# A change to a kernel

A Trainium2 kernel in raw Bass. Each change is traced through the code before it is run; then its result is given, and at the end why.

## The inputs

From the reference program:

~~~python
kernel_name = 'mk_seq_postln_d1_jaxref_r8_859f54'
~~~

The reference program's inputs, by name, type and shape:

~~~text
L0_attn_x: float32 [1, 2048, 128]
L0_attn_Wqkv: float32 [1536, 128]
L0_attn_Wo: float32 [128, 512]
L0_ffn_ln_g: float32 [128]
L0_ffn_ln_b: float32 [128]
L0_ffn_aw1: float32 [128, 512]
L0_ffn_ab1: float32 [512]
L0_ffn_aw2: float32 [512, 128]
L0_ffn_ab2: float32 [128]
L0_ffn_gate_w: float32 [128, 6]
L0_ffn_gate_b: float32 [6]
L0_ffn_ew1: float32 [6, 128, 256]
L0_ffn_eb1: float32 [6, 256]
L0_ffn_ew2: float32 [6, 256, 128]
L0_ffn_eb2: float32 [6, 128]
L0_ffn_gens: float32 [4, 128, 128]
L0_ffn_gc_w: float32 [256, 1]
L0_ffn_gc_b: float32 [1]
~~~

## The kernel

This version passes the check below. Parts that the changes do not touch are left out, as marked.

~~~python
from contextlib import ExitStack
import concourse.bass as bass
from concourse import mybir
F32 = mybir.dt.float32
F32R = mybir.dt.float32r
BF16 = mybir.dt.bfloat16
I32 = mybir.dt.int32
ALU = mybir.AluOpType
ACT = mybir.ActivationFunctionType
AX = mybir.AxisListType
P = 128
T = 2048
E = 128
H = 8
D = 64
CH = 512
NC = T // CH
NT = T // P
TPC = CH // P
NEG = -1e30
LEAD = 22
PAIRS = [2 * (c + 1) for c in range(NC)]
PAIR0 = [sum(PAIRS[:c]) for c in range(NC + 1)]
NP = PAIR0[NC]
UNIT0 = [sum(TPC * (b + 1) for b in range(c)) for c in range(NC + 1)]
NU = UNIT0[NC]
EPS = 1e-5
NA = 4
NX = 6
NXB = 2
NB = NA + NX * NXB
N_SMALL = 9
N_VEC = 5 + NB
NROT = 4
SQUARINGS = 10
HALF = NROT // 2
EARLY = 5
CHOOSE = 12
CHOOSE_TANH = 9
LOGIT_BANK = (5, 7)
EARLY_FEATURES = 3
LAG = 3
RING = 4
NORM_STEPS = (3, 5, 5, 12)
LAYER1 = [P * j if j < NA else 2 * NA * P + P * (j - NA) for j in range(NB)]
LAYER2 = [NA * P + P * j if j < NA else 2 * NA * P + NX * NXB * P + P * (j - NA) for j in range(NB)]
W_COLS = 2 * NB * P
W_PARTS = 8
TURN_AT = {1: 5, 3: 6, 5: 7, 7: 8, 9: 9, 11: 10}
SQUARE_AT = {2: 5, 4: 6, 6: 7, 8: 8, 10: 9}
PRODUCT_AT = {12: 0, 13: 1, 14: 2}
FIRST_TANH_AT = 1
FIRST_WEIGHTS_AT = 3
FEATURES_AT = {0: 2, 2: 3}
LOW_AT = {1: 2, 3: 3}
LOGITS_AT, CHOOSE_AT = 4, 5
CHOOSE_STEPS = (5, 4, 0, 4)
WEIGHTS_AT = {10: 2, 12: 3}
WEIGHTS_LOW_AT = {11: 2, 13: 3}
T_ABEL, T_SPLIT, T_ROTATE, T_NONABEL, T_GATE, T_TANH, T_MIX, T_TURN, T_NORM = 1, 3, 5, 6, 7, 8, 9, 11, 12
def ln_steps(n):
    return 3 * n + 13
def chunk_of(starts, n):
    return max(c for c in range(NC) if starts[c] <= n)
def at(g, per, local):
    i, offset = g
    return i * (2 * per) + (offset * per + local)
def plus(g, n):
    return (g[0], g[1] + n)
def index(g):
    return g[0] * 2 + g[1]
def wait(eng, sem, value):
    if not isinstance(value, int) or value > 0:
        eng.wait_ge(sem, value)
PROJECT = {0: (0, 1), 6: (1, 1), 10: (2, 1), 16: (3, 1)}
OUTPUT = {5: (3, -1), 7: (0, 0), 12: (1, 0), 19: (2, 0)}
V_HIGH, V_LOW = 15, (16, 18)
DONE = {PAIR0[c + 1] + 2: (c, 0) for c in range(NC)}
def due(table, p, after, h):
    for slot, (c, ahead) in table.items():
        if (slot + after) % NP == p:
            of = h + ahead - (slot + after) // NP
            if 0 <= of < H:
                return [(c, of)]
    return []
def units(p, h):
    for n in (2 * p + LEAD, 2 * p + LEAD + 1):
        of, u = (h, n) if n < NU else (h + 1, n - NU)
        if 0 <= of < H:
            yield of, u
def unit_place(u):
    c = chunk_of(UNIT0, u)
    r, j = divmod(u - UNIT0[c], c + 1)
    return c, r, j, (CH if j < c else P * (r + 1))
def q_place(h, c):
    return (c + h % 2 if c == NC - 1 else c) * CH
def attention(nc, acc, ident, pos, qk, v_all, x, w_qkv, w_o, pe2, load_early):
    with ExitStack() as ctx:
        def sb(name, shape, dt=F32):
            return ctx.enter_context(nc.sbuf_tensor(name, shape, dt))
        def psum(name, shape, dt=F32):
            return ctx.enter_context(nc.psum_tensor(name, shape, dt))
        def sem(name):
            return ctx.enter_context(nc.semaphore(name))
# ... lines 105 to 109 left out
        wol = sb("wol", [P, H, E], F32R)
        v1 = sb("v1", [P, 2, NT, 2 * D], F32R)
        v2 = sb("v2", [P, 2, NT, D], F32R)
        q1 = sb("q1", [P, T + CH], F32R)
        q2 = sb("q2", [P, T + CH], F32R)
# ... lines 115 to 129 left out
        qk_hi, qk_lo = qk[:, 0, :], qk[:, 1, :]
        sums = slice(D, P)
        x_tok = probs[:].rearrange("p b j q -> p (b j q)").rearrange("p (n e) -> p n e", e=E)
        wq_raw = acc[:, 0:12 * P].rearrange("p (n e) -> p n e", n=12)
        wo_raw = v_all[:, 0, :, :].rearrange("p t d -> p (t d)").rearrange("p (h r d) -> p h r d", h=H, r=2)
        scores = psum("scores", [P, 2, 2, CH])
        o_ps = psum("o_ps", [P, CH])
        max_ps = psum("max_ps", [P, 2, CH])
        side_ps = psum("side_ps", [P, CH])
        names = """loaded_w_qkv loaded_w_o loaded_x loaded_positions identity_made masks_made ones_beside_v_made
            rows_beside_qk_made sum_cleared maxima_cleared setup_turned setup_high_ready setup_low_ready v_projected
            v_copied v_high_ready v_low_ready qk_projected qk_positioned qk_high_ready qk_low_ready
            max_operands_moved score_operands_moved max_scores_ready tile_max_ready row_max_ready row_max_turned
            max_row_moved scores_ready probs_ready probs_high_ready probs_low_ready pv_done
            head_out_high_ready head_out_low_ready sums_turned sums_inverted inverse_turned
            output_projected output_scaled output_added""".split()
        S = {n: sem(n) for n in names}
        block = ctx.enter_context(nc.Block())
        def group(n, hi):
            if n < 3:
                if n == 2:
                    return wvh if hi else wvl
                return (wth if hi else wtl)[:, 4 * n:4 * (n + 1), :, :].rearrange("p h s d -> p (h s d)")
            if n < 7:
                return (xh if hi else xl)[:, (n - 3) * CH:(n - 2) * CH]
            return (woh if hi else wol)[:, 4 * (n - 7):4 * (n - 6), :].rearrange("p h e -> p (h e)")
        def high(n):
            return group(n, True)
        GROUPS = 3 + 4 + 2
        @block.sync
        def _(sp):
            w_rows = w_qkv.rearrange("(h s d) e -> s d h e", h=H, s=3)
            for s in range(2):
                sp.dma_start(wq_raw[s * D:(s + 1) * D, 0:H, :], w_rows[s]).then_inc(S["loaded_w_qkv"], 16)
            v_rows = w_rows[2].rearrange("d (n r) e -> r d n e", r=2)
            for r in range(2):
                sp.dma_start(wq_raw[r * D:(r + 1) * D, H:H + H // 2, :], v_rows[r]).then_inc(S["loaded_w_qkv"], 16)
            sp.dma_start(x_tok, x.rearrange("b (n p) e -> p (b n) e", p=P)).then_inc(S["loaded_x"], 16)
            for r in range(2):
                sp.dma_start(wo_raw[:, :, r, :], w_o.rearrange("e (h d) -> e h d", d=D)).then_inc(S["loaded_w_o"], 16)
            sp.dma_start(pos[:], pe2).then_inc(S["loaded_positions"], 16)
            def move(out, src, signal):
                sp.dma_start(out.bitcast(F32), src.bitcast(F32)).then_inc(S[signal], 16)
            def section(h):
                for p in range(NP):
                    for c, of in due(PROJECT, p, 1, h):
                        ks = slice(c * CH, (c + 1) * CH)
                        qs = slice(q_place(of, c), q_place(of, c) + CH)
                        if of == 1 and c == 0:
                            sp.wait_ge(S["v_projected"], NT)
                        sp.wait_ge(S["qk_high_ready"], of * NC + c + 1)
                        move(k1[0:D, of % 2, ks], qk_hi[D:P, :], "max_operands_moved")
                        move(k1[D:P, of % 2, ks], qk_hi[D:P, :], "max_operands_moved")
                        if c < NC - 1:
                            wait(sp, S["scores_ready"], (of - 1) * NP + PAIR0[c + 1])
                        else:
                            wait(sp, S["scores_ready"], (of - 2) * NP + PAIR0[c + 1])
                        move(q1[0:D, qs], qk_hi[0:D, :], "max_operands_moved")
                        sp.wait_ge(S["qk_low_ready"], of * NC + c + 1)
                        move(q1[D:P, qs], qk_lo[0:D, :], "max_operands_moved")
                        move(q2[0:D, qs], qk_hi[0:D, :], "score_operands_moved")
                        move(k2[0:D, of % 2, ks], qk_lo[D:P, :], "score_operands_moved")
                    for of, u in units(p, h):
                        c = chunk_of(UNIT0, u)
                        if u + 1 == UNIT0[c + 1]:
                            sp.wait_ge(S["row_max_turned"], of * NC + c + 1)
                            row = q2[D:D + 1, q_place(of, c):q_place(of, c) + CH].rearrange("o (r a j) -> o r a j", r=TPC, a=TPC)
                            for a in range(TPC):
                                move(row[:, :, a, :], m_turn[32 * a:32 * a + TPC, :], "max_row_moved")
# ... lines 199 to 203 left out
            sp.wait_ge(S["score_operands_moved"], 32 * H * NC)
            sp.wait_ge(S["v_low_ready"], 2 * H)
            load_early(sp)
        @block.gpsimd
        def _(pool):
# ... lines 209 to 217 left out
            pool.affine_select(out=mask_kq[:], in_=mask_kq[:], compare_op=ALU.is_ge, fill=NEG, base=-P,
                               pattern=[[1, 2 * P]], channel_multiplier=-1).then_inc(S["masks_made"], 1)
            pool.wait_ge(S["masks_made"], 4)
            pool.memset(q2[D:P, :].bitcast(F32), 0.0).then_inc(S["rows_beside_qk_made"], 1)
            pool.memset(k2[D:P, :, :].bitcast(F32), 0.0).then_inc(S["rows_beside_qk_made"], 1)
            pool.wait_ge(S["rows_beside_qk_made"], 2)
            pool.memset(k2[D:D + 1, :, :].bitcast(F32), 1.0).then_inc(S["rows_beside_qk_made"], 1)
            pool.wait_ge(S["rows_beside_qk_made"], 3)
            for b in range(2):
                pool.memset(v1[:, b, :, D:2 * D].bitcast(F32), 1.0).then_inc(S["ones_beside_v_made"], 1)
            pool.wait_ge(S["sum_cleared"], 1)
            def section(h):
                for p in range(NP):
                    if 0 <= h < H:
                        n = h * NP + p
                        c = chunk_of(PAIR0, p)
                        lo = CH // 2 if p == PAIR0[c + 1] - 1 else 0
                        wait(pool, S["probs_high_ready"], n + 1)
                        wait(pool, S["pv_done"], n - 1)
                        pool.tensor_tensor(probs_l[:, p % 2, :, lo:CH], probs[:, p % 2, :, lo:CH],
                                           probs_h[:, n % 3, :, lo:CH], ALU.subtract).then_inc(S["probs_low_ready"], 1)
                    for c, of in due(OUTPUT, p, 0, h):
                        qs = slice(c * CH, (c + 1) * CH)
                        pool.wait_ge(S["output_scaled"], of * NC + c + 1)
                        wait(pool, S["output_added"], of * NC + c)
                        pool.tensor_tensor(acc[:, qs], acc[:, qs], scaled[:], ALU.add).then_inc(S["output_added"], 1)
            for h in range(H + 1):
                section(h)
        @block.scalar
        def _(act):
            for n in range(GROUPS):
                act.wait_ge(S["setup_turned"], n + 1)
                act.activation(high(n), scores[:, n % 4 // 2, n % 2, :], ACT.Copy).then_inc(S["setup_high_ready"], 1)
            def section(h):
                for p in range(NP):
                    for c, of in due(DONE, p, 0, h):
                        act.wait_ge(S["pv_done"], of * NP + PAIR0[c + 1])
                        wait(act, S["output_projected"], of * NC + c - 1)
                        act.activation(oh[0:D, c % 2, :], o_ps[0:D, :], ACT.Copy).then_inc(S["head_out_high_ready"], 1)
                    for c, of in due(PROJECT, p, 1, h):
                        n = of * NC + c
                        act.wait_ge(S["qk_positioned"], n + 1)
                        wait(act, S["max_operands_moved"], 64 * n)
                        wait(act, S["score_operands_moved"], 32 * n)
                        act.activation(qk_hi, side_ps[:], ACT.Copy).then_inc(S["qk_high_ready"], 1)
                    if 0 <= h < H:
                        n = h * NP + p
                        c = chunk_of(PAIR0, p)
                        lo = CH // 2 if p == PAIR0[c + 1] - 1 else 0
                        act.wait_ge(S["scores_ready"], n + 1)
                        wait(act, S["probs_low_ready"], n - 1)
                        act.activation(probs[:, p % 2, :, lo:CH], scores[:, p % 2, :, lo:CH], ACT.Exp,
                                       scale=D ** -0.5).then_inc(S["probs_ready"], 1)
                        wait(act, S["pv_done"], n - 2)
                        act.activation(probs_h[:, n % 3, :, lo:CH], scores[:, p % 2, :, lo:CH], ACT.Exp,
                                       scale=D ** -0.5).then_inc(S["probs_high_ready"], 1)
                    if h < 0 and p < NT:
                        act.wait_ge(S["v_projected"], p + 1)
                        act.activation(v_all[:, :, p, :], scores[:, p % 4 // 2, p % 2, :].rearrange("p (h d) -> p h d", h=H),
                                       ACT.Copy).then_inc(S["v_copied"], 1)
                    if p == V_HIGH and 0 <= h + 1 < H:
                        wait(act, S["pv_done"], h * NP)
                        act.wait_ge(S["v_copied"], NT)
                        act.activation(v1[:, (h + 1) % 2, :, 0:D], v_all[:, h + 1, :, :], ACT.Copy).then_inc(S["v_high_ready"], 1)
            for h in range(-1, H + 1):
                section(h)
        @block.vector
        def _(dve):
            for n in range(GROUPS):
                dve.wait_ge(S["setup_high_ready"], n + 1)
                dve.tensor_tensor(group(n, False), scores[:, n % 4 // 2, n % 2, :], high(n), ALU.subtract).then_inc(S["setup_low_ready"], 1)
            dve.memset(acc[:], 0.0).then_inc(S["sum_cleared"], 1)
            dve.memset(m_max[:], 0.0).then_inc(S["maxima_cleared"], 1)
            dve.wait_ge(S["maxima_cleared"], 1)
            def section(h):
                for p in range(NP):
                    for c, of in due(DONE, p, 0, h):
                        n = of * NC + c
                        wait(dve, S["output_scaled"], n - 1)
                        dve.wait_ge(S["pv_done"], of * NP + PAIR0[c + 1])
                        dve.transpose(l_rows[sums, c % 2, :], o_ps[sums, :]).then_inc(S["sums_turned"], 1)
                        dve.wait_ge(S["head_out_high_ready"], n + 1)
                        wait(dve, S["output_projected"], n - 1)
                        dve.tensor_tensor(oh[D:P, c % 2, :], o_ps[0:D, :], oh[0:D, c % 2, :], ALU.subtract).then_inc(S["head_out_low_ready"], 1)
                    for c, of in due(PROJECT, p, 1, h):
                        n = of * NC + c
                        dve.wait_ge(S["qk_high_ready"], n + 1)
                        wait(dve, S["max_operands_moved"], 64 * n)
                        wait(dve, S["score_operands_moved"], 32 * n)
                        dve.tensor_tensor(qk_lo, side_ps[:], qk_hi, ALU.subtract).then_inc(S["qk_low_ready"], 1)
                    for c, of in due(DONE, p, 1, h):
                        n = of * NC + c
                        dve.wait_ge(S["sums_turned"], n + 1)
                        wait(dve, S["inverse_turned"], n)
                        for rows in (slice(0, D), sums):
                            dve.reciprocal(l_inv[rows, :], l_rows[sums, c % 2, :].rearrange("p (b j) -> p b j", j=32)[:, :, 0]).then_inc(S["sums_inverted"], 1)
                        dve.wait_ge(S["sums_inverted"], 2 * (n + 1))
                        dve.transpose(l_rows[:, c % 2, :].rearrange("p (b j) -> p b j", j=32),
                                      l_inv[:].unsqueeze(2).to_broadcast([P, CH // 32, 32])).then_inc(S["inverse_turned"], 1)
                    for of, u in units(p, h):
                        c, r, j, width = unit_place(u)
                        if u == UNIT0[c]:
                            wait(dve, S["row_max_ready"], of * NC + c)
                        dve.wait_ge(S["max_scores_ready"], of * NU + u + 1)
                        dve.tensor_reduce(m_part[:, r, j:j + 1], max_ps[:, u % 2, 0:width], AX.X, ALU.max).then_inc(S["tile_max_ready"], 1)
                        if u + 1 == UNIT0[c + 1]:
                            n = of * NC + c
                            dve.wait_ge(S["tile_max_ready"], of * NU + u + 1)
                            wait(dve, S["row_max_turned"], n)
                            dve.tensor_reduce(m_max[:, 0:TPC], m_part[:, :, 0:c + 1], AX.X, ALU.max, negate=True).then_inc(S["row_max_ready"], 1)
                            dve.wait_ge(S["row_max_ready"], n + 1)
                            wait(dve, S["max_row_moved"], 64 * n)
                            dve.transpose(m_turn[:], m_max[:]).then_inc(S["row_max_turned"], 1)
                    for c, of in due(OUTPUT, p, 0, h):
                        n = of * NC + c
                        dve.wait_ge(S["output_projected"], n + 1)
                        dve.wait_ge(S["inverse_turned"], n + 1)
                        wait(dve, S["output_added"], n)
                        dve.tensor_tensor(scaled[:], side_ps[:], l_rows[:, c % 2, :], ALU.mult).then_inc(S["output_scaled"], 1)
                    for c, of in due(PROJECT, p, 0, h):
                        dve.wait_ge(S["qk_projected"], of * NC + c + 1)
                        dve.tensor_tensor(side_ps[:], side_ps[:], pos[:, c * CH:(c + 1) * CH], ALU.add).then_inc(S["qk_positioned"], 1)
                    if p in V_LOW and 0 <= h + 1 < H:
                        b, part = (h + 1) % 2, V_LOW.index(p)
                        ts = slice(part * NT // 2, (part + 1) * NT // 2)
                        dve.wait_ge(S["v_high_ready"], h + 2)
                        dve.tensor_tensor(v2[:, b, ts, :], v_all[:, h + 1, ts, :], v1[:, b, ts, 0:D], ALU.subtract).then_inc(S["v_low_ready"], 1)
            dve.wait_ge(S["loaded_positions"], 16)
            for h in range(-1, H + 1):
                section(h)
        @block.tensor
        def _(pe):
            pe.wait_ge(S["identity_made"], 2)
            for n in range(GROUPS):
                if n >= 4:
                    pe.wait_ge(S["setup_low_ready"], n - 3)
                if n == 0:
                    pe.wait_ge(S["loaded_w_qkv"], 64)
                if n == 3:
# ... lines 357 to 368 left out
            def project_v(n):
                if n == 0:
                    pe.wait_ge(S["setup_low_ready"], GROUPS)
                if n >= 4:
                    pe.wait_ge(S["v_copied"], n - 3)
                ts = slice(n * P, (n + 1) * P)
                for k, (a, w) in enumerate(((xh, wvh), (xh, wvl), (xl, wvh))):
                    last = pe.matmul(scores[:, n % 4 // 2, n % 2, :], a[:, ts], w, start=(k == 0), stop=(k == 2))
                last.then_inc(S["v_projected"], 1)
            def project(h, c):
                xs = slice(c * CH, (c + 1) * CH)
                for k, (w, a) in enumerate(((wth, xh), (wth, xl), (wtl, xh))):
                    last = pe.matmul(side_ps[:], w[:, h, :, :].rearrange("p s d -> p (s d)"), a[:, xs], start=(k == 0), stop=(k == 2))
                last.then_inc(S["qk_projected"], 1)
            def maximum(h, u):
                c, r, j, width = unit_place(u)
                if u == UNIT0[c]:
                    pe.wait_ge(S["max_operands_moved"], 64 * (h * NC + c + 1))
                wait(pe, S["tile_max_ready"], h * NU + u - 1)
                n = max(width, 2 * P)
                ks = slice(j * CH, j * CH + n)
                tile = q_place(h, c) + r * P
                last = pe.matmul(max_ps[:, u % 2, 0:n], q1[:, tile:tile + P], k1[:, h % 2, ks], start=True, stop=(j < c))
                if j == c:
                    last = pe.matmul(max_ps[:, u % 2, width - P:width], mask_kq[:, P:2 * P], ident_b[:], start=False, stop=True)
                last.then_inc(S["max_scores_ready"], 1)
            def output(h, c):
                pe.wait_ge(S["head_out_low_ready"], h * NC + c + 1)
                for part, w in enumerate((woh, wol)):
                    last = pe.matmul(side_ps[:], w[:, h, :], oh[:, c % 2, :], start=(part == 0), stop=(part == 1))
                last.then_inc(S["output_projected"], 1)
            def score_pair(h, p):
                c = chunk_of(PAIR0, p)
                b = h % 2
                if p == PAIR0[c]:
                    pe.wait_ge(S["max_row_moved"], 64 * (h * NC + c + 1))
                    pe.wait_ge(S["score_operands_moved"], 32 * (h * NC + c + 1))
                wait(pe, S["probs_high_ready"], h * NP + p - 1)
                for j in range(2):
                    kb = 2 * (p - PAIR0[c]) + j
                    diag = kb - TPC * c
                    lo = P * min(diag, 2) if diag > 0 else 0
                    ks = slice(kb * P, (kb + 1) * P)
                    qs = slice(q_place(h, c) + lo, q_place(h, c) + CH)
                    into = scores[:, p % 2, j, lo:CH]
                    pe.matmul(into, k1[:, b, ks], q1[:, qs], start=True, stop=False)
                    last = pe.matmul(into, k2[:, b, ks], q2[:, qs], start=False, stop=(diag < 0))
                    if diag >= 0:
                        m0 = 0 if diag == 3 else P
                        last = pe.matmul(scores[:, p % 2, j, (diag + 1) * P - (2 * P - m0):(diag + 1) * P], ident_b[:],
                                         mask_kq[:, m0:2 * P], start=False, stop=True)
                last.then_inc(S["scores_ready"], 1)
            def pv_pair(h, p):
                n = h * NP + p
                c = chunk_of(PAIR0, p)
                pe.wait_ge(S["probs_low_ready"], n + 1)
                if p == PAIR0[c]:
                    if p == 0:
                        pe.wait_ge(S["v_low_ready"], 2 * (h + 1))
                    wait(pe, S["sums_turned"], h * NC + c)
                    wait(pe, S["head_out_low_ready"], h * NC + c)
                for j in range(2):
                    kb = 2 * (p - PAIR0[c]) + j
                    diag = kb - TPC * c
                    lo = P * min(diag, 2) if diag > 0 else 0
                    hi_v = v1[:, h % 2, kb, :]
                    lo_v = v2[:, h % 2, kb, :]
                    for k, (v, rows, pr) in enumerate(((hi_v, P, probs_h[:, n % 3, j, lo:CH]),
                                                       (lo_v, D, probs_h[:, n % 3, j, lo:CH]),
                                                       (hi_v, P, probs_l[:, p % 2, j, lo:CH]))):
                        last = pe.matmul(o_ps[0:rows, lo:CH], v, pr, start=(p == PAIR0[c] and j == 0 and k == 0),
                                         stop=(p == PAIR0[c + 1] - 1 and j == 1 and k == 2))
                last.then_inc(S["pv_done"], 1)
            side = []
            def side_bank(evacuated, value):
                if side:
                    pe.wait_ge(S[side[0][0]], side[0][1])
                side[:] = [(evacuated, value)]
            def section(h):
                for p in range(NP):
                    if 0 <= h < H:
                        score_pair(h, p)
                    for of, u in units(p, h):
                        maximum(of, u)
                    for c, of in due(OUTPUT, p, 0, h):
                        side_bank("output_scaled", of * NC + c + 1)
                        output(of, c)
                    for c, of in due(PROJECT, p, 0, h):
                        side_bank("qk_low_ready", of * NC + c + 1)
                        project(of, c)
                    if h < 0 and p < NT:
                        project_v(p)
                    if p >= 2 and 0 <= h < H:
                        pv_pair(h, p - 2)
                    if p < 2 and h > 0:
                        pv_pair(h - 1, NP - 2 + p)
            pe.wait_ge(S["masks_made"], 4)
            section(-1)
            pe.wait_ge(S["ones_beside_v_made"], 2)
            pe.wait_ge(S["rows_beside_qk_made"], 3)
            for h in range(H + 1):
                section(h)
def layer_norm(dve, sem, base, src, dst, buf, n):
    stats, mean_var, s, pause = buf
    var, half, guess, t, bits = (s[:, i, 0:n] for i in range(5))
    if not isinstance(base, int) or base > 0:
        dve.wait_ge(sem, base)
    for i in range(n):
        dve.bn_stats(stats[:, i, :], src[:, i, :]).then_inc(sem, 1)
        yield
    dve.wait_ge(sem, base + n)
    dve.memset(pause, 0.0).then_inc(sem, 1)
    yield
    base = base + 1
    for i in range(n):
        dve.bn_aggr(mean_var[:, i, :], stats[:, i, :]).then_inc(sem, 1)
        yield
    dve.wait_ge(sem, base + 2 * n)
    dve.tensor_scalar(var, mean_var[:, 0:n, 1], EPS, None, ALU.add).then_inc(sem, 1)
    yield
    base = base + 2 * n
    dve.wait_ge(sem, base + 1)
    dve.tensor_scalar(bits.bitcast(I32), var.bitcast(I32), 1, None, ALU.logical_shift_right).then_inc(sem, 1)
    yield
    dve.wait_ge(sem, base + 2)
    dve.tensor_scalar(guess.bitcast(I32), bits.bitcast(I32), -1, 0x5F3759DF, ALU.mult, ALU.add).then_inc(sem, 1)
    yield
    for k in range(3):
        dve.wait_ge(sem, base + 3 + 3 * k)
        dve.tensor_tensor(t, guess, guess, ALU.mult).then_inc(sem, 1)
        yield
        dve.wait_ge(sem, base + 4 + 3 * k)
        dve.scalar_tensor_tensor(half, var, -0.5, t, ALU.mult, ALU.mult).then_inc(sem, 1)
        yield
        dve.wait_ge(sem, base + 5 + 3 * k)
        dve.scalar_tensor_tensor(guess, half, 1.5, guess, ALU.add, ALU.mult).then_inc(sem, 1)
        yield
    dve.wait_ge(sem, base + 12)
    for i in range(n):
        dve.tensor_scalar(dst[:, i, :], src[:, i, :], mean_var[:, i, 0:1], guess[:, i:i + 1],
                          ALU.subtract, ALU.mult).then_inc(sem, 1)
        yield
class Early:
    def __init__(self, pos, qk, v_all, sems):
        self.x_in = pos[:].rearrange("p (n e) -> p n e", e=E)
        self.gens = qk[:, 0, :].bitcast(F32).rearrange("p (r j) -> p r j", r=NROT)
        small = qk[:, 1, :].bitcast(F32)
        self.vec_rows = small[0:N_VEC, 0:P]
        self.gw, self.gb, self.gcb = small[:, P:P + NX], small[:, P + NX:P + 2 * NX], small[:, P + 2 * NX:P + 2 * NX + 1]
        free = v_all[:].rearrange("p h t d -> p (h t d)")
        self.w_raw = free[:, 0:W_COLS]
        self.n2, self.y2 = (free[:, a:a + T].rearrange("p (n e) -> p n e", e=E) for a in (W_COLS, W_COLS + T))
        self.sems = sems
    def load(self, sp, x, ln_g, ln_b, aw1, ab1, aw2, ab2, gate_w, gate_b, ew1, eb1, ew2, eb2, gens, gc_w, gc_b):
        S = self.sems
        def row(a, n=1):
            return self.vec_rows[a:a + n, :]
# ... lines 526 to 535 left out
        A, X = NA * P, NX * NXB * P
# ... lines 537 to 541 left out
def feed_forward(nc, early, acc, ident, eb2, out):
    with ExitStack() as ctx:
        def sb(name, shape, dt=F32):
            return ctx.enter_context(nc.sbuf_tensor(name, shape, dt))
        def sem(name):
            return ctx.enter_context(nc.semaphore(name))
# ... lines 548 to 581 left out
        before = sb("before", [P, NX, NX])
# ... lines 583 to 604 left out
        ps = ctx.enter_context(nc.psum_tensor("ps_ffn", [P, 8, CH], F32))
# ... lines 606 to 617 left out
        S = {n: sem("ffn_" + n) for n in names}
        S.update(early.sems)
        block = ctx.enter_context(nc.Block())
        def tiles(h):
            return slice(h * NT // 2, (h + 1) * NT // 2)
        def half(h):
            return slice(HALF * h, HALF * (h + 1))
        def product(h):
            return ps[:, 6 + h, 0:HALF * P].rearrange("p (r j) -> p r j", r=HALF)
        def turn_bank(h):
            return ps[:, 6 + h, HALF * P:2 * HALF * P].rearrange("p (r j) -> p r j", r=HALF)
        @block.sync
        def _(sp):
            sp.wait_ge(S["eb2_cleared"], 1)
            for row in (0, 32):
                sp.dma_start(eb2_rows[row:row + NX, :], eb2).then_inc(S["loaded_eb2"], 16)
            o_v = out.rearrange("b (n p) e -> p (b n) e", p=P)
            for c in range(NC):
                sp.wait_ge(S["last_norm_steps"], ln_steps(TPC) * (c + 1))
                sp.dma_start(o_v[:, TPC * c:TPC * (c + 1), :], y2[:, TPC * c:TPC * (c + 1), :]).then_inc(S["output_stored"], 16)
            sp.wait_ge(S["output_stored"], 16 * NC)
        PART = W_COLS // W_PARTS
        @block.gpsimd
        def _(pool):
# ... lines 642 to 658 left out
            for k in range(W_PARTS):
                cols = slice(k * PART, (k + 1) * PART)
                pool.wait_ge(S["weights_high_ready"], k + 1)
                pool.tensor_tensor(w_lo[:, cols], w_raw[:, cols], w_hi[:, cols], ALU.subtract).then_inc(S["weights_low_ready"], 1)
            def section(c, first=False):
                for j in range(NB):
                    if first and j + 1 == min(PRODUCT_AT):
                        pool.wait_ge(S["squared_exponential_taken"], 2 * SQUARINGS)
                        pool.tensor_tensor(e_last[:], e_sum[:, NROT - 1, :], ident[:], ALU.add).then_inc(S["last_exponential_ready"], 1)
                    if j < NA:
                        pool.wait_ge(S["dense_high_ready"], c * NA + (j + 1))
                    else:
                        pool.wait_ge(S["hidden_high_ready"], c * (NB - NA) + (j - NA + 1))
                    wait(pool, S["second_layer_done"], c * NB + (j - RING + 1))
                    r = j % RING
                    pool.tensor_tensor(hid_lo[:, r, :], hid[:, r, :], hid_hi[:, r, :], ALU.subtract).then_inc(S["hidden_low_ready"], 1)
            section(0, first=True)
            with pool.Fori(1, NC) as c:
                section(c)
        @block.scalar
        def _(act):
# ... lines 680 to 693 left out
            def turned(k):
                for h in range(2):
                    act.wait_ge(S["exponential_turned"], 2 * k + h + 1)
                    act.activation(e_turn[:, half(h), :], turn_bank(h), ACT.Copy).then_inc(S["turned_exponential_taken"], 1)
            def squared(k):
                for h in range(2):
                    act.wait_ge(S["exponential_squared"], 2 * k + h + 1)
                    act.activation(e_sum[:, half(h), :], product(h), ACT.Copy).then_inc(S["squared_exponential_taken"], 1)
            def to_features(c):
                cs = slice(c * CH, (c + 1) * CH)
                act.wait_ge(S["vectors_ready"], 1)
                act.wait_ge(S["features_turned"], c + 1)
                src = ps[:, c if c < 2 else 7, :]
                act.activation(xn[:, cs], src, ACT.Identity, scale=g_col, bias=b_col).then_inc(S["features_ready"], 1)
                act.activation(xn_hi[:, cs], src, ACT.Identity, scale=g_col, bias=b_col).then_inc(S["features_ready"], 1)
            def gap_tanh(h):
                act.wait_ge(S["choice_steps"], CHOOSE * h + CHOOSE_TANH)
                act.activation(gap_t[:, tiles(h)], gap[:, tiles(h)], ACT.Tanh, scale=0.5).then_inc(S["gap_tanh_ready"], 1)
            def weights_high(c):
                act.wait_ge(S["expert_weights_turned"], c + 1)
                act.activation(wt[0:64, c * CH:(c + 1) * CH], ps[0:64, 2 + c if c < 2 else 7, :], ACT.Copy).then_inc(S["expert_weights_high_ready"], 1)
            def weight_high(part):
                cols = slice(part * PART, (part + 1) * PART)
                act.wait_ge(S["early_weights_loaded"], 16 * 4)
                act.activation(w_hi[:, cols], w_raw[:, cols], ACT.Copy).then_inc(S["weights_high_ready"], 1)
# ... lines 719 to 733 left out
            def high(c, j):
                r = j % RING
                wait(act, S["second_layer_done"], c * NB + (j - RING + 1))
                act.wait_ge(S["hidden_weighted"], c * (NB - NA) + (j - NA + 1))
                act.activation(hid_hi[:, r, :], hid[:, r, :], ACT.Copy).then_inc(S["hidden_high_ready"], 1)
            def section(c, cur, prev, first=False, second=False):
                for j in range(NB):
                    if cur:
                        bias = ab1_col[:, j:j + 1] if j < NA else eb1_col[:, j - NA:j - NA + 1]
                        act.wait_ge(S["hidden_scores_ready"], c * NB + (j + 1))
                        wait(act, S["hidden_low_ready"], c * NB + (j - RING + 1))
                        act.activation(hid[:, j % RING, :], ps[:, j % 2, :], ACT.Gelu, bias=bias).then_inc(S["hidden_ready"], 1)
                        if j > NA:
                            high(c, j - 1)
                    if first and j == FIRST_TANH_AT:
                        gap_tanh(0)
                    if first and j == FIRST_WEIGHTS_AT:
                        for n in range(2):
                            weights_high(n)
                    if second and j in FEATURES_AT:
                        to_features(FEATURES_AT[j])
                    if second and j == CHOOSE_AT + 2:
                        gap_tanh(1)
                    if second and j in WEIGHTS_AT:
                        weights_high(WEIGHTS_AT[j])
                    if first and j in TURN_AT:
                        turned(TURN_AT[j])
                    if first and j in SQUARE_AT:
                        squared(SQUARE_AT[j])
                    if first and j in PRODUCT_AT:
                        k = PRODUCT_AT[j]
                        act.wait_ge(S["rotation_multiplied"], k + 1)
                        if k < HALF:
                            act.activation(rot[:, k, :], product(0)[:, 0, :], ACT.Copy).then_inc(S["rotation_taken"], 1)
                        else:
                            act.activation(rot_hi[:], product(0)[:, 0, :], ACT.Copy).then_inc(S["rotation_high_ready"], 1)
                    if prev and j == T_ABEL:
                        act.wait_ge(S["second_layer_done"], (c - 1) * NB + NA)
                        wait(act, S["mix_steps"], (c - 1) * 3)
                        act.activation(abel[:], ps[:, 4, :], ACT.Identity, bias=ab2_col).then_inc(S["abel_ready"], 1)
                    if prev and j == T_SPLIT:
                        act.wait_ge(S["moe_summed"], c)
                        wait(act, S["moe_rotated"], c - 1)
                        act.activation(moe_hi[:], ps[:, 5, :], ACT.Copy).then_inc(S["moe_high_ready"], 1)
                    if prev and j == T_NONABEL:
                        act.wait_ge(S["moe_rotated"], c)
                        wait(act, S["gate_summed"], c - 1)
                        wait(act, S["mix_steps"], (c - 1) * 3)
                        act.activation(nonabel[:], ps[:, 6, :], ACT.Copy).then_inc(S["nonabel_ready"], 1)
                    if prev and j == T_TANH:
                        act.wait_ge(S["gate_summed"], c)
                        wait(act, S["mix_steps"], (c - 1) * 3)
                        act.activation(gate[:], ps[:, 7, :], ACT.Tanh, scale=0.5, bias=gcb_half[:]).then_inc(S["gate_tanh_ready"], 1)
                if cur:
                    high(c, NB - 1)
# ... lines 789 to 795 left out
        def _(dve):
            dve.memset(eb2_rows[:], 0.0).then_inc(S["eb2_cleared"], 1)
            dve.memset(wt[64:P, :].bitcast(F32), 0.0).then_inc(S["weights_cleared"], 1)
            def residual(c):
                dve.wait_ge(S["attention_turned"], c + 1)
                dve.tensor_tensor(u[:, TPC * c:TPC * (c + 1), :], ps[:, c, :].rearrange("p (t e) -> p t e", e=E),
                                  x_in[:, TPC * c:TPC * (c + 1), :], ALU.add).then_inc(S["residual_ready"], 1)
            def norms(h):
                n = NT // 2
                dve.wait_ge(S["residual_ready"], 2 * h + 2)
                yield from layer_norm(dve, S["first_norms_steps"], 2 * h * ln_steps(n), u[:, tiles(h), :], y1[:, tiles(h), :], ln_buf, n)
                yield from layer_norm(dve, S["first_norms_steps"], (2 * h + 1) * ln_steps(n), y1[:, tiles(h), :], n2[:, tiles(h), :], ln_buf, n)
            def input_low(c):
                cs = slice(c * CH, (c + 1) * CH)
                dve.wait_ge(S["features_ready"], 2 * (c + 1))
                dve.tensor_tensor(xn_lo[:, cs], xn[:, cs], xn_hi[:, cs], ALU.subtract).then_inc(S["features_low_ready"], 1)
            def add_gate_bias(h):
                n = NT // 2
                dve.wait_ge(S["logits_ready"], 2 * h + 2)
                dve.tensor_tensor(logits[:, tiles(h), :],
                                  ps[:, LOGIT_BANK[h], h * n * NX:(h + 1) * n * NX].rearrange("p (t e) -> p t e", e=NX),
                                  gb.unsqueeze(1).to_broadcast([P, n, NX]), ALU.add).then_inc(S["logits_biased"], 1)
            def choose(h):
# ... lines 819 to 841 left out
                dve.wait_ge(S["choice_steps"], base + 6)
                dve.scalar_tensor_tensor(second_first[:], rank[:], 1.0, first[:], ALU.is_equal, ALU.subtract).then_inc(S["choice_steps"], 1)
                yield
                dve.wait_ge(S["choice_steps"], base + 7)
                dve.scalar_tensor_tensor(chosen[:], second_first[:], -1.0, values, ALU.mult, ALU.mult).then_inc(S["choice_steps"], 1)
                yield
                dve.wait_ge(S["choice_steps"], base + 8)
                dve.tensor_reduce(gap[:, ts], chosen[:], AX.X, ALU.add).then_inc(S["choice_steps"], 1)
                yield
                dve.wait_ge(S["gap_tanh_ready"], h + 1)
                dve.tensor_tensor(mix_w[:], second_first[:], gap_t[:, ts].unsqueeze(2).to_broadcast(part), ALU.mult).then_inc(S["choice_steps"], 1)
                yield
                dve.tensor_scalar(chosen[:], rank[:], 1.5, None, ALU.is_lt).then_inc(S["choice_steps"], 1)
                yield
                dve.wait_ge(S["choice_steps"], base + 11)
                dve.tensor_tensor(mix_w[:], chosen[:], mix_w[:], ALU.subtract).then_inc(S["choice_steps"], 1)
                yield
                dve.wait_ge(S["choice_steps"], base + 12)
                for col in (0, 32):
                    dve.tensor_scalar(w_pad[:, ts, col:col + NX], mix_w[:], 0.5, None, ALU.mult).then_inc(S["padded_weights_ready"], 1)
                yield
            def weights_low(c):
                cs = slice(c * CH, (c + 1) * CH)
                dve.wait_ge(S["expert_weights_high_ready"], c + 1)
                dve.tensor_tensor(wt[32:64, cs], ps[32:64, 2 + c if c < 2 else 7, :], wt[32:64, cs], ALU.subtract).then_inc(S["expert_weights_low_ready"], 1)
            dve.wait_ge(S["early_x_loaded"], 16)
            residual(0)
# ... lines 869 to 886 left out
            dve.wait_ge(S["eb2_high_ready"], 1)
            dve.tensor_tensor(eb2_lo[:], eb2_rows[:], eb2_hi[:], ALU.subtract).then_inc(S["expert_weights_low_ready"], 1)
            def section(c, cur, prev, first=False, second=False):
                rest, choice = norms(1), choose(1)
                for j in range(NB):
                    if second and j in LOW_AT:
                        input_low(LOW_AT[j])
                    if second and j == CHOOSE_AT:
                        add_gate_bias(1)
                    if second and 0 <= j - CHOOSE_AT < len(CHOOSE_STEPS):
                        for _ in range(CHOOSE_STEPS[j - CHOOSE_AT]):
                            next(choice, None)
                    if second and j in WEIGHTS_LOW_AT:
                        weights_low(WEIGHTS_LOW_AT[j])
                    if first and j == max(PRODUCT_AT) + 1:
                        dve.wait_ge(S["rotation_high_ready"], 1)
                        dve.tensor_tensor(rot_lo[:], product(0)[:, 0, :], rot_hi[:], ALU.subtract).then_inc(S["rotation_low_ready"], 1)
                    for _ in range(5 if first else 0):
                        next(rest, None)
                    if cur and j < NA:
                        r = j % RING
                        dve.wait_ge(S["hidden_ready"], c * NB + (j + 1))
                        wait(dve, S["second_layer_done"], c * NB + (j - RING + 1))
                        dve.tensor_copy(hid_hi[:, r, :], hid[:, r, :]).then_inc(S["dense_high_ready"], 1)
                    if first and j == FIRST_TANH_AT:
                        for _ in first_choice:
                            pass
                    if first and j == FIRST_WEIGHTS_AT:
                        for n in range(2):
                            weights_low(n)
                    if cur and j >= NA:
                        n = j - NA
                        dve.wait_ge(S["hidden_ready"], c * NB + (j + 1))
                        dve.wait_ge(S["expert_weight_spread"], c * NX + (n // NXB + 1))
                        dve.tensor_tensor(hid[:, j % RING, :], hid[:, j % RING, :], ps[:, 2 + n // NXB % 2, :], ALU.mult).then_inc(S["hidden_weighted"], 1)
                    if prev and j == T_SPLIT:
                        dve.wait_ge(S["moe_high_ready"], c)
                        dve.tensor_tensor(moe_lo[:], ps[:, 5, :], moe_hi[:], ALU.subtract).then_inc(S["moe_low_ready"], 1)
                    if prev and j == T_MIX:
                        base = (c - 1) * 3
                        dve.wait_ge(S["nonabel_ready"], c)
                        dve.wait_ge(S["abel_ready"], c)
                        wait(dve, S["mix_steps"], base)
                        dve.tensor_tensor(delta[:], nonabel[:], abel[:], ALU.subtract).then_inc(S["mix_steps"], 1)
                        dve.wait_ge(S["gate_tanh_ready"], c)
                        dve.wait_ge(S["mix_steps"], base + 1)
                        dve.scalar_tensor_tensor(delta[:], gate[:], 1.0, delta[:], ALU.add, ALU.mult).then_inc(S["mix_steps"], 1)
                        dve.wait_ge(S["mix_steps"], base + 2)
                        wait(dve, S["mixed_turned"], c - 1)
                        dve.scalar_tensor_tensor(mixed[:], delta[:], 0.5, abel[:], ALU.mult, ALU.add).then_inc(S["mix_steps"], 1)
                    if prev and j == T_NORM:
                        dve.wait_ge(S["mixed_turned"], c)
                        ts = bass.ds((c - 1) * TPC, TPC)
                        wait(dve, S["last_norm_steps"], ln_steps(TPC) * (c - 1))
                        dve.scalar_tensor_tensor(last_sum[:], y1[:, ts, :], 2.0, ps[:, 6, :].rearrange("p (t e) -> p t e", e=E),
                                                 ALU.mult, ALU.add).then_inc(S["second_residual_ready"], 1)
                        dve.wait_ge(S["second_residual_ready"], c)
                        norm = layer_norm(dve, S["last_norm_steps"], ln_steps(TPC) * (c - 1), last_sum[:], y2[:, ts, :], ln_buf, TPC)
                    if prev and j >= T_NORM:
                        for _ in range(NORM_STEPS[j - T_NORM]):
                            next(norm)
# ... lines 948 to 953 left out
        def _(pe):
# ... lines 955 to 959 left out
            def turn(src, h, signal):
                for i in range(HALF):
                    last = pe.transpose(turn_bank(h)[:, i, :], src[:, HALF * h + i, :], ident[:])
                last.then_inc(S[signal], 1)
            def multiply(into, left_t, right, h):
                for i in range(HALF):
                    last = pe.matmul(into[:, i, :], left_t[:, HALF * h + i, :], right[:, HALF * h + i, :], start=True, stop=True)
                return last
# ... lines 968 to 981 left out
            def turn_e(k):
                for h in range(2):
                    if k == 0:
                        pe.wait_ge(S["exponential_taken"], h + 1)
                    else:
                        pe.wait_ge(S["squared_exponential_taken"], 2 * (k - 1) + h + 1)
                    for i in range(HALF):
                        pe.matmul(turn_bank(h)[:, i, :], e_sum[:, HALF * h + i, :], ident[:], start=True, stop=False)
                        last = pe.matmul(turn_bank(h)[:, i, :], eyes[:, 0, :], eyes[:, 0 if k == SQUARINGS else 1, :],
                                         start=False, stop=True)
                    last.then_inc(S["exponential_turned"], 1)
            def square(k):
                for h in range(2):
                    pe.wait_ge(S["turned_exponential_taken"], 2 * k + h + 1)
                    multiply(product(h), e_turn, e_sum, h).then_inc(S["exponential_squared"], 1)
            def to_features(c):
                pe.wait_ge(S["first_norms_steps"], 2 * ln_steps(NT // 2) * (c // 2 + 1))
                bank = c if c < 2 else 7
                if c == 2:
                    pe.wait_ge(S["rotation_multiplied"], 3)
                if c == 3:
                    pe.wait_ge(S["features_ready"], 2 * c)
                for t in range(TPC):
                    last = pe.transpose(ps[:, bank, t * P:(t + 1) * P], n2[:, c * TPC + t, :], ident[:])
                last.then_inc(S["features_turned"], 1)
            def gate_logits(c):
                pe.wait_ge(S["features_ready"], 2 * c + 1 if c < 2 else 2 * NC)
                for t in range(c * TPC, (c + 1) * TPC):
                    last = pe.matmul(ps[:, LOGIT_BANK[c // 2], t * NX:(t + 1) * NX], xn[:, t * P:(t + 1) * P], gw, start=True, stop=True)
                last.then_inc(S["logits_ready"], 1)
# ... lines 1012 to 1024 left out
            def weights_turned(c):
                bank = 2 + c if c < 2 else 7
                pe.wait_ge(S["padded_weights_ready"], 3 if c < 2 else 5)
                if c == 2:
                    pe.wait_ge(S["gate_tanh_ready"], 1)
                if c == 3:
                    pe.wait_ge(S["expert_weights_low_ready"], 1 + c)
                for t in range(TPC):
                    last = pe.transpose(ps[0:64, bank, t * P:(t + 1) * P], w_pad[:, c * TPC + t, :], ident[:])
                last.then_inc(S["expert_weights_turned"], 1)
            def chunk(a, c):
                return a[:, bass.ds(c * CH, CH)]
# ... lines 1037 to 1129 left out
def transformer_block(nc, x, w_qkv, w_o, ln_g, ln_b, aw1, ab1, aw2, ab2, gate_w, gate_b, ew1, eb1, ew2, eb2,
                      gens, gc_w, gc_b, pe2, out):
    ffn_arrays = (x, ln_g, ln_b, aw1, ab1, aw2, ab2, gate_w, gate_b, ew1, eb1, ew2, eb2, gens, gc_w, gc_b)
    with ExitStack() as ctx:
        def sb(name, shape, dt=F32):
            return ctx.enter_context(nc.sbuf_tensor(name, shape, dt))
# ... lines 1136 to 1139 left out
        v_all = sb("v_all", [P, H, NT, D])
        loaded = {name: ctx.enter_context(nc.semaphore(name)) for name in ("early_x_loaded", "early_generators_loaded",
# ... lines 1142 to 1145 left out
_INS = ["L0_attn_x", "L0_attn_Wqkv", "L0_attn_Wo", "L0_ffn_ln_g", "L0_ffn_ln_b", "L0_ffn_aw1", "L0_ffn_ab1",
        "L0_ffn_aw2", "L0_ffn_ab2", "L0_ffn_gate_w", "L0_ffn_gate_b", "L0_ffn_ew1", "L0_ffn_eb1", "L0_ffn_ew2",
        "L0_ffn_eb2", "L0_ffn_gens", "L0_ffn_gc_w", "L0_ffn_gc_b"]
def position_table():
    import numpy as np
    pos = np.arange(T, dtype=np.float32)[:, None]
    div = np.exp(np.arange(0, D, 2, dtype=np.float32) * np.float32(-np.log(10000.0) / D))
    angle = pos * div
    table = np.stack([np.sin(angle), np.cos(angle)], axis=-1).reshape(T, D).astype(np.float32)
    return np.ascontiguousarray(np.concatenate([table.T, table.T], axis=0))
def kernel(**inputs):
    import concourse.bacc as bacc
    import numpy as np
    from concourse.bass_utils import run_bass_kernel_spmd
    nc = bacc.Bacc("TRN2", target_bir_lowering=False, num_devices=1)
    arrays = {name: np.ascontiguousarray(inputs[name]) for name in _INS}
    arrays["positions"] = position_table()
    args = [nc.dram_tensor(name, a.shape, F32, kind="ExternalInput").ap() for name, a in arrays.items()]
    args.append(nc.dram_tensor("out", (1, T, E), F32, kind="ExternalOutput").ap())
    transformer_block(nc, *args)
    result = run_bass_kernel_spmd(nc, [arrays], core_ids=[0])
    return result.results[0]["out"]
~~~

## The check

Each version is built for the chip and then run in the instruction-level simulator with its race detector on. The run must end, and the outputs must be finite and agree with the reference within bounds. A version can fail by a data race, a semaphore race, a deadlock, NaN or inf, wrong values, a read of memory that it has not written, or a refusal by the build. The simulator fills memory that was never written with NaN and refuses most reads of bytes that still belong to an earlier tile. The race detector takes semaphore waits and drains, with what follows from them, as order. Queue order serves between TensorE's matmuls and transposes, except in the row-tile case below; on another engine it does not order a compute instruction's write after an earlier compute instruction's read, whatever the distance. It also counts as data races, when nothing orders them, two engines on one PSUM bank and 32-partition quadrant, reads included; two matmuls from different row tiles of one tiling mode into one bank and quadrant; and two Pool instructions in which different Q7 cores both read or both write the same 16 partitions, the cores being counted from each operand's start partition. A wait on an engine's compute instruction covers its earlier compute instructions. Most reads of SBUF or PSUM bytes last written under another tensor's name are refused, padding included.

## Change 1, to the kernel above

~~~diff
--- before.py
+++ after.py
@@ -74,9 +74,13 @@
         eng.wait_ge(sem, value)
 PROJECT = {0: (0, 1), 6: (1, 1), 10: (2, 1), 16: (3, 1)}
 OUTPUT = {5: (3, -1), 7: (0, 0), 12: (1, 0), 19: (2, 0)}
-V_HIGH, V_LOW = 15, (16, 18)
+V_HIGH, V_LOW, FIRST_V_LOW = 15, (16, 18), (0, 1)
 DONE = {PAIR0[c + 1] + 2: (c, 0) for c in range(NC)}
+FIRST_PROJECT = {0: 0, 2: 1, 5: 2, 9: 3}
+FIRST_UNITS = 5
 def due(table, p, after, h):
+    if h < 0:
+        return [(FIRST_PROJECT[p - after], 0)] if table is PROJECT and p - after in FIRST_PROJECT else []
     for slot, (c, ahead) in table.items():
         if (slot + after) % NP == p:
             of = h + ahead - (slot + after) // NP
@@ -84,6 +88,11 @@
                 return [(c, of)]
     return []
 def units(p, h):
+    if h < 0:
+        for n in (2 * (p - FIRST_UNITS), 2 * (p - FIRST_UNITS) + 1):
+            if n >= 0:
+                yield 0, n
+        return
     for n in (2 * p + LEAD, 2 * p + LEAD + 1):
         of, u = (h, n) if n < NU else (h + 1, n - NU)
         if 0 <= of < H:
@@ -171,7 +180,7 @@
             def move(out, src, signal):
                 sp.dma_start(out.bitcast(F32), src.bitcast(F32)).then_inc(S[signal], 16)
             def section(h):
-                for p in range(NP):
+                for p in range(NP if h >= 0 else NT):
                     for c, of in due(PROJECT, p, 1, h):
                         ks = slice(c * CH, (c + 1) * CH)
                         qs = slice(q_place(of, c), q_place(of, c) + CH)
@@ -227,7 +236,7 @@
                 pool.memset(v1[:, b, :, D:2 * D].bitcast(F32), 1.0).then_inc(S["ones_beside_v_made"], 1)
             pool.wait_ge(S["sum_cleared"], 1)
             def section(h):
-                for p in range(NP):
+                for p in range(NP if h >= 0 else NT):
                     if 0 <= h < H:
                         n = h * NP + p
                         c = chunk_of(PAIR0, p)
@@ -249,7 +258,7 @@
                 act.wait_ge(S["setup_turned"], n + 1)
                 act.activation(high(n), scores[:, n % 4 // 2, n % 2, :], ACT.Copy).then_inc(S["setup_high_ready"], 1)
             def section(h):
-                for p in range(NP):
+                for p in range(NP if h >= 0 else NT):
                     for c, of in due(DONE, p, 0, h):
                         act.wait_ge(S["pv_done"], of * NP + PAIR0[c + 1])
                         wait(act, S["output_projected"], of * NC + c - 1)
@@ -289,8 +298,12 @@
             dve.memset(acc[:], 0.0).then_inc(S["sum_cleared"], 1)
             dve.memset(m_max[:], 0.0).then_inc(S["maxima_cleared"], 1)
             dve.wait_ge(S["maxima_cleared"], 1)
+            def v_low(h, part):
+                b, ts = h % 2, slice(part * NT // 2, (part + 1) * NT // 2)
+                dve.wait_ge(S["v_high_ready"], h + 1)
+                dve.tensor_tensor(v2[:, b, ts, :], v_all[:, h, ts, :], v1[:, b, ts, 0:D], ALU.subtract).then_inc(S["v_low_ready"], 1)
             def section(h):
-                for p in range(NP):
+                for p in range(NP if h >= 0 else NT):
                     for c, of in due(DONE, p, 0, h):
                         n = of * NC + c
                         wait(dve, S["output_scaled"], n - 1)
@@ -337,11 +350,10 @@
                     for c, of in due(PROJECT, p, 0, h):
                         dve.wait_ge(S["qk_projected"], of * NC + c + 1)
                         dve.tensor_tensor(side_ps[:], side_ps[:], pos[:, c * CH:(c + 1) * CH], ALU.add).then_inc(S["qk_positioned"], 1)
-                    if p in V_LOW and 0 <= h + 1 < H:
-                        b, part = (h + 1) % 2, V_LOW.index(p)
-                        ts = slice(part * NT // 2, (part + 1) * NT // 2)
-                        dve.wait_ge(S["v_high_ready"], h + 2)
-                        dve.tensor_tensor(v2[:, b, ts, :], v_all[:, h + 1, ts, :], v1[:, b, ts, 0:D], ALU.subtract).then_inc(S["v_low_ready"], 1)
+                    if p in V_LOW and 0 < h + 1 < H:
+                        v_low(h + 1, V_LOW.index(p))
+                    if p in FIRST_V_LOW and h == 0:
+                        v_low(h, FIRST_V_LOW.index(p))
             dve.wait_ge(S["loaded_positions"], 16)
             for h in range(-1, H + 1):
                 section(h)
@@ -445,7 +457,7 @@
                     pe.wait_ge(S[side[0][0]], side[0][1])
                 side[:] = [(evacuated, value)]
             def section(h):
-                for p in range(NP):
+                for p in range(NP if h >= 0 else NT):
                     if 0 <= h < H:
                         score_pair(h, p)
                     for of, u in units(p, h):
~~~

### Trace

1. Hunks in order.
- Constants and `due`: `FIRST_V_LOW = (0, 1)`, `FIRST_PROJECT = {0: 0, 2: 1, 5: 2, 9: 3}`, `FIRST_UNITS = 5`. For h < 0, `due` answers only PROJECT, from the new table.
- `units`: for h < 0 it yields head 0, units 2(p-5) and 2(p-5)+1.
- SP, Pool, ACT `section`: range becomes NT = 16 slots for h = -1 (was NP = 20).
- DVE: helper `v_low`, same 16-slot range; `v2` / `v_low_ready` work for head 0 moves from section -1 (p = 16, 18) to section 0 (p = 0, 1).
- PE `section`: same range. Affected: `scores`, `max_ps`, `side_ps` banks, and the chain of waits across section -1.

2. Unit coverage. Constants: PAIR0 = [0,2,6,12,20], UNIT0 = [0,4,12,24,40], NU = 40. Old section -1: n = 2p+22, so units begin at p = 9 (u = 0,1) and end at p = 19 (u = 20,21). New: p = 5 gives 0,1; p = 10 gives 10,11; p = 15 gives 20,21. Section 0 at p = 0 gives n = 22,23 in both. No unit is lost or doubled; the loops on SP, DVE and PE use the same generator.

3. Other tables under the h < 0 branch. In section -1, OUTPUT and DONE formerly gave `of` = -1 or -2, rejected by `0 <= of < H`; the new empty list agrees. With `after` = 1, PROJECT falls on p = 1, 3, 6, 10, all below 16. Section 0 still projects head 1 from the old table. Closed.

4. Can the earlier projections starve or cycle? PE p = 0: project(0,0); p = 2: `side_bank` waits `qk_low_ready` 1, which DVE gives at its p = 1 after ACT's `qk_high_ready` 1. PE p = 5: units 0,1 wait `max_operands_moved` 64, filled by SP at p = 1; then `qk_low_ready` 2 from DVE p = 3. PE p = 7: u = 4 needs 128, moved by SP at p = 3. PE p = 11: u = 12 needs 192, moved by SP at p = 6. SP p = 6 does the c = 2 moves before the row move for u = 3, needing `row_max_turned` 1 from DVE p = 6. The `scores_ready` waits for head 0 are non-positive. ACT before writing `qk_hi` for n = 3 waits `max_operands_moved` 192 and `score_operands_moved` 96, both from SP p = 6. Every wait points at earlier slots; no cycle.

5. Moved `v_low`. ACT's V_HIGH at p = 15 of section -1 still lies within 16 slots: `act.wait_ge(S["v_copied"], NT)`, then `v1[:, 0, :, 0:D]`. DVE section 0, p = 0 and 1: `v_high_ready` >= 1, then two halves of `v2[:, 0]`, bringing `v_low_ready` to 2. PE's `pv_pair(0, 0)` at p = 2 waits 2(0+1) = 2. Does DVE depend on that pv to reach p = 1? Its p = 0 needs units 22,23 and `qk_projected` 5, both issued by PE at p = 0; its p = 1 needs `qk_high_ready` 5, which ACT gives after `qk_positioned` 5, and units 24,25, issued at PE p = 1. None waits on the pv. Head 1 still follows at p = 16, 18 of section 0. Counts and the data order of v2 hold.

6. The removed wait. In the old DVE stream the head 0 block at p = 16 of section -1 carried `dve.wait_ge(S["v_high_ready"], h + 2)`, i.e. 1. DVE units 16 to 21 at p = 17 to 19 came after it. Did another engine lean on that order? The candidate is `scores`, which serves both `project_v` and `score_pair`.
- `project_v(n)` writes `scores[:, n % 4 // 2, n % 2, :]`: n = 12 to [0,0], 13 to [0,1], 14 to [1,0], 15 to [1,1].
- ACT reads the same bank in its copy at slot p = n and signals `v_copied`.
- The only PE wait on this is `pe.wait_ge(S["v_copied"], n - 3)`, which at n = 15 is 12. That covers the copies n = 0 to 11.
- `score_pair(0, 0)` writes `scores[:, 0, 0, :]` and `scores[:, 0, 1, :]`, the banks of n = 12 and 13; it needs `v_copied` >= 14 known to PE. `score_pair(0, 1)` uses the banks of 14 and 15.

7. Old cover for that reuse: PE at p = 19 had u = 21 waiting `tile_max_ready` 20. Unit 19 on DVE came after `v_high_ready` 1, which ACT gives after `v_copied` 16. So all four banks were drained, by implication, before section 0.

8. New cover, collecting what PE has waited on by `score_pair(0, 0)`:
- p = 15: `tile_max_ready` up to 20, then `v_copied` 12 in project_v(15).
- Between sections: `ones_beside_v_made` 2 and `rows_beside_qk_made` 3, which are Pool memsets not behind the ACT copies.
- In score_pair(0,0): `max_row_moved` 64, `score_operands_moved` 32, and `probs_high_ready` with value -1, which `wait` skips.

What does `tile_max_ready` 20 imply about ACT? DVE's last wait on ACT in section -1 is `qk_high_ready` 4 at p = 10. ACT issues that qk_high at its p = 10 before its v copy of p = 10, so it covers copies 0 to 9 only. The V_HIGH wait is now in DVE section 0, p = 0, after units 22,23, whose results PE has not yet waited on. `max_row_moved` 64 and `score_operands_moved` 32 come from chunk 0, earlier still.

9. Is there a rescue inside score_pair? Its `k1`/`q1` matmul with `start=True` into `scores[:, 0, 0, 0:CH]` follows those waits directly. Queue order on PE orders it after project_v(13), not after ACT's read. So ACT's read of n = 12 and n = 13 is unordered with PE's write: the same PSUM bank, all four quadrants. The Trainium skill's PSUM page says TensorE writing a bank that ScalarE accesses at once is a collision that the hardware does not arbitrate. It is also a plain write after read, so the projected V could be overwritten before copying.

10. `score_pair(0, 1)` at p = 1: between the two pairs PE waits `tile_max_ready` 21 and 22 for units 22,23 and `qk_low_ready` 4 through `side_bank`. DVE unit 21 still lies in section -1, without V_HIGH before it. Its `probs_high_ready` value is 0, skipped. So the banks of n = 14 and 15 are likewise uncovered.

11. Remaining places: Pool does nothing in section -1, so its range is harmless. The order of Pool's q2 memset and SP's row moves may lie in SP's left-out lines 199 to 203; the verdict does not rest on it.

12. Weighing: unit counts, project pacing and v_low counts close without a cycle. The missing order between ACT's copies of V tiles 12 to 15 and PE's first score matmuls does not close, and it is absent from the semaphore graph on every schedule. The forecast is a data race on the `scores` PSUM banks at the start of section 0; wrong V values would be only its consequence.

Verdict before the run: it fails with a data race (chance of passing: 4 in 100).

### Result

The version failed with a data race.

~~~text
PsumBankConflict: PSUM bank conflict (core 0): PE WRITE(scores) and the earlier Activation READ(scores) both use PSUM bank 0, partitions 0-31, and nothing orders them: the earlier instruction is Activation instruction #26 and engine PE is only synchronized with Activation instructions through #25.
Prior Instruction I-1181 : ACT Activation wait:S[v_projected]>=13 out=[dt.float32@v_all_set+768:[[8192, 128], [1024, 8], [1, 64]]] in=[dt.float32@scores_set:[[2048, 128], [1, 512]], 0, 1, 0] func=ActivationFunctionType.Copy  update:S[v_copied]++1
Current Instruction I-4008 :  PE Matmult wait:S[score_operands_moved]>=32 out=[dt.float32@scores_set:[[2048, 128], [1, 512]]] in=[dt.float32r@q1_set:[[2560, 128], [1, 512]], dt.float32r@k1_set:[[4096, 128], [1, 128]]] start_tensor_calc=True stop_tensor_calc=False tile_size=(128, 128) tile_position=(0, 0) 
~~~

## Trying a fix

Steps 8 and 9: ACT #26, waiting v_projected 13, is the copy of V tile 12; PE write I-4008 is score_pair(0, 0), synchronized only through #25. Step 10's tiles 14 and 15 need v_copied 16 as well, so one wait between the sections covers all four.

~~~diff
--- before.py
+++ after.py
@@ -477,4 +477,5 @@
             pe.wait_ge(S["masks_made"], 4)
             section(-1)
+            pe.wait_ge(S["v_copied"], NT)
             pe.wait_ge(S["ones_beside_v_made"], 2)
             pe.wait_ge(S["rows_beside_qk_made"], 3)
~~~

With v_copied at 16, every ACT read of the V tiles precedes both first score pairs. ACT reaches its sixteenth copy using only section -1 work: v_projected 16, and at slot 10 the moves of SP slot 6. So the wait closes no cycle, and no count or space changes. The remaining risk is a hidden fault: the earlier row moves into q2 against the Pool memset likely rest on left-out SP lines that already order them. Chance of passing: 88 in 100.

The patched version passed the check.

The run confirms that the patch cures the fault; the patched version was not run on a chip. PE gives up overlapping `score_pair(0, 0)` with V copies 14 and 15, whose banks `score_pair(0, 1)` is the first to reuse. "every ACT read of the V tiles" is too wide: the wait covers the 16 copies out of `scores`, not the later `v_all` read for `v1`. The remark on `q2` guessed at left-out lines.

## Why change 1 failed

The deciding rule comes from the check: two engines on one PSUM bank and quadrant must be ordered. Before the change, DVE's `v_high_ready` wait in section -1 protected these lines, because PE's later `tile_max_ready` 20 carried it on. The Trainium skill's PSUM page adds that such an overlap raises `PSUM_COLLISION` and that the colliding reader mostly gets wrong data. On a chip the V values would be at risk where the two overlap, and would be lost where PE's write comes before ACT's read; how often either would happen is not known.

The trace in hindsight. The forecast of a data race was right, and steps 6 to 9 decided it.

Step 4 is false in "Every wait points at earlier slots": its own example has SP at p = 6 waiting for `row_max_turned` 1 from DVE at p = 6, the same slot. No cycle follows from that.

Step 11 left the order of Pool's `q2` memset and SP's row moves to left-out lines; the patched version passes with both unchanged, so the check finds no fault there. Step 10's second place was not reported; the same added wait covers it.

To carry over. When a block with its waits moves later on one engine, list which other engines relied on those waits through a further semaphore, and recount what each still knows before it reuses memory that another engine has read or written, here a PSUM bank.
